# Vector-engine prologue of the adaLN attention and FFN kernel: order of the masked-weight chunks, their low parts and the first two conditioned tiles

A Trainium2 kernel in raw Bass, reviewed for correctness before it was run.

## The reference

~~~python
import numpy as np
import jax
import jax.numpy as jnp
def _softmax(x, axis=-1):
    return jax.nn.softmax(x, axis=axis)
def _gelu(x):
    return jax.nn.gelu(x, approximate=True)
def _silu(x):
    return jax.nn.silu(x)
def _sigmoid(x):
    return jax.nn.sigmoid(x)
def _layernorm(x, axis=-1, eps=1e-05):
    m = jnp.mean(x, axis=axis, keepdims=True)
    v = jnp.var(x, axis=axis, keepdims=True)
    return (x - m) / jnp.sqrt(v + eps)
def _scatter_add(tgt, idx, src, axis=0):
    return tgt.at[idx].add(src)
def _segment_sum(src, seg, n):
    return jax.ops.segment_sum(src, seg, n)
kernel_name = 'mk_adaln_attn_ffn_d1_seqx_r8_8e0554'
def setup_inputs(seed: int=0):
    np.random.seed(seed)
    _w = jnp.asarray
    def _rec_inputs():
        import jax
        import jax.numpy as jnp
        _rk = jax.random.key(seed)
        x = -0.000125 + 0.9999 * jax.random.normal(jax.random.fold_in(_rk, 1), (32, 32, 512), jnp.float32)
        _lenS = 32 - jax.random.randint(jax.random.fold_in(_rk, 7), (32,), 0, max(1, 32 // 4) + 1, jnp.int32)
        _lenS2 = 32 - jax.random.randint(jax.random.fold_in(_rk, 8), (32,), 0, max(1, 32 // 4) + 1, jnp.int32)
        cond_128 = 0.0061147 + 1.02565 * jax.random.normal(jax.random.fold_in(_rk, 11), (32, 128), jnp.float32)
        fside_S_0 = -0.022604 + 0.987366 * jax.random.normal(jax.random.fold_in(_rk, 12), (32,), jnp.float32)
        return (x, cond_128, fside_S_0)
    x, cond_128, fside_S_0 = _rec_inputs()
    def _L0_cond_setup():
        import jax, jax.numpy as jnp
        import numpy as np
        K = 8
        T = 1.0
        D_EMBD = 128
        IN_C = 32
        OUT_C = 32
        BS = 32
        H = 512
        HID = 128
        key = jax.random.key(seed)
        ks = jax.random.split(key, 10)
        s = lambda fan_in: 1.0 / np.sqrt(fan_in)
        return {'x': jax.random.normal(ks[0], (BS, IN_C, H), dtype=jnp.float32), 'embedding': jax.random.normal(ks[1], (BS, D_EMBD), dtype=jnp.float32), 'W0': jax.random.normal(ks[2], (D_EMBD, HID), dtype=jnp.float32) * s(D_EMBD), 'b0': jnp.zeros((HID,), dtype=jnp.float32), 'W1': jax.random.normal(ks[3], (HID, HID), dtype=jnp.float32) * s(HID), 'b1': jnp.zeros((HID,), dtype=jnp.float32), 'W2': jax.random.normal(ks[4], (HID, K), dtype=jnp.float32) * s(HID), 'b2': jnp.zeros((K,), dtype=jnp.float32), 'weight': jax.random.normal(ks[5], (K, OUT_C, IN_C, 1), dtype=jnp.float32) * s(IN_C), 'bias_k': jax.random.normal(ks[6], (K, OUT_C), dtype=jnp.float32) * 0.1}
    _L0_cond_all = _L0_cond_setup()
    _L0_cond_in = {k: v for k, v in _L0_cond_all.items() if k in ('W0', 'b0', 'W1', 'b1', 'W2', 'b2', 'weight', 'bias_k')}
    del _L0_cond_all
    def _L0_attn_setup():
        import math
        import jax, jax.numpy as jnp
        import numpy as np
        IN_F, OUT_F, HID = (512, 512, 512)
        WINDOW, STRIPES = (6, 3)
        def make_sparse_mask(n_in=IN_F, n_out=OUT_F, window=WINDOW, stripes=STRIPES):
            m = np.zeros((n_in, n_out), dtype=np.float32)
            stride = int(math.sqrt(n_in))
            for k in range(stripes):
                ps = stride * k
                for i in range(0, n_in, window):
                    m[ps + i:ps + i + window, i:i + window] = 1.0
            mb = m.astype(bool)
            return jnp.asarray((mb | mb.T).astype(np.float32))
        key = jax.random.key(seed)
        k1, k2, k3, k4 = jax.random.split(key, 4)
        scale = 1.0 / math.sqrt(IN_F)
        x = jax.random.normal(k1, (8, 96, IN_F), dtype=jnp.float32)
        w1 = jax.random.normal(k2, (HID, IN_F), dtype=jnp.float32) * scale
        w2 = jax.random.normal(k3, (OUT_F, HID), dtype=jnp.float32) * scale
        b2 = jax.random.normal(k4, (OUT_F,), dtype=jnp.float32) * scale
        return {'x': x, 'w1': w1, 'w2': w2, 'b2': b2, 'sparse_mask': make_sparse_mask()}
    _L0_attn_all = _L0_attn_setup()
    _L0_attn_in = {k: v for k, v in _L0_attn_all.items() if k in ('w1', 'w2', 'b2', 'sparse_mask')}
    del _L0_attn_all
    def _L0_cond2_setup():
        import jax, jax.numpy as jnp
        import numpy as np
        from jax import lax
        N, C_IN, L = (32, 32, 512)
        C_OUT, K, GROUPS = (32, 9, 4)
        C_DIM, PAD, STRIDE = (128, 4, 1)
        key = jax.random.key(seed)
        k1, k2, k3, k4, k5 = jax.random.split(key, 5)
        x = jax.random.normal(k1, (N, C_IN, L), dtype=jnp.float32)
        c = jax.random.normal(k2, (N, C_DIM), dtype=jnp.float32)
        weight = jax.random.normal(k3, (C_OUT, C_IN // GROUPS, K), dtype=jnp.float32)
        c_weight = jax.random.normal(k4, (C_OUT, C_DIM), dtype=jnp.float32)
        bias = jax.random.normal(k5, (C_OUT,), dtype=jnp.float32)
        return {'x': x, 'c': c, 'weight': weight, 'c_weight': c_weight, 'bias': bias}
    _L0_cond2_all = _L0_cond2_setup()
    _L0_cond2_in = {k: v for k, v in _L0_cond2_all.items() if k in ('weight', 'c_weight')}
    del _L0_cond2_all
    def _L0_ffn_setup():
        import jax, jax.numpy as jnp
        import numpy as np
        import math
        B, S, IN, OUT = (4, 256, 512, 512)
        E, R, K = (8, 64, 128)
        SCALE = 64.0 / 64.0
        MULTIPLIER = 1.0
        key = jax.random.key(seed)
        ks = jax.random.split(key, 6)
        return {'x': jax.random.normal(ks[0], (B, S, IN), jnp.float32), 'W_org': jax.random.normal(ks[1], (OUT, IN), jnp.float32) * 0.02, 'lora_down': jax.random.normal(ks[2], (E, IN, R), jnp.float32) * 0.02, 'lora_up': jax.random.normal(ks[3], (E, R, OUT), jnp.float32) * 0.02, 'lora_keys': jax.random.normal(ks[4], (E, K), jnp.float32), 'Wq': jax.random.normal(ks[5], (K, IN), jnp.float32) * 0.02}
    _L0_ffn_all = _L0_ffn_setup()
    _L0_ffn_in = {k: v for k, v in _L0_ffn_all.items() if k in ('W_org', 'lora_down', 'lora_up', 'lora_keys', 'Wq')}
    del _L0_ffn_all
    return {'x': x, 'cond_128': cond_128, 'fside_S_0': fside_S_0, 'L0_cond_W0': _L0_cond_in['W0'], 'L0_cond_b0': _L0_cond_in['b0'], 'L0_cond_W1': _L0_cond_in['W1'], 'L0_cond_b1': _L0_cond_in['b1'], 'L0_cond_W2': _L0_cond_in['W2'], 'L0_cond_b2': _L0_cond_in['b2'], 'L0_cond_weight': _L0_cond_in['weight'], 'L0_cond_bias_k': _L0_cond_in['bias_k'], 'L0_attn_w1': _L0_attn_in['w1'], 'L0_attn_w2': _L0_attn_in['w2'], 'L0_attn_b2': _L0_attn_in['b2'], 'L0_attn_sparse_mask': _L0_attn_in['sparse_mask'], 'L0_cond2_weight': _L0_cond2_in['weight'], 'L0_cond2_c_weight': _L0_cond2_in['c_weight'], 'L0_ffn_W_org': _L0_ffn_in['W_org'], 'L0_ffn_lora_down': _L0_ffn_in['lora_down'], 'L0_ffn_lora_up': _L0_ffn_in['lora_up'], 'L0_ffn_lora_keys': _L0_ffn_in['lora_keys'], 'L0_ffn_Wq': _L0_ffn_in['Wq']}
def reference(x, cond_128, fside_S_0, L0_cond_W0, L0_cond_b0, L0_cond_W1, L0_cond_b1, L0_cond_W2, L0_cond_b2, L0_cond_weight, L0_cond_bias_k, L0_attn_w1, L0_attn_w2, L0_attn_b2, L0_attn_sparse_mask, L0_cond2_weight, L0_cond2_c_weight, L0_ffn_W_org, L0_ffn_lora_down, L0_ffn_lora_up, L0_ffn_lora_keys, L0_ffn_Wq):
    import jax
    import jax.numpy as jnp
    def _L0_cond_ref(x, embedding, W0, b0, W1, b1, W2, b2, weight, bias_k):
        import jax, jax.numpy as jnp
        import numpy as np
        K = 8
        T = 1.0
        D_EMBD = 128
        IN_C = 32
        OUT_C = 32
        BS = 32
        H = 512
        HID = 128
        h = jax.nn.gelu(embedding @ W0 + b0, approximate=False)
        h = jax.nn.gelu(h @ W1 + b1, approximate=False)
        att = jax.nn.softmax((h @ W2 + b2) / T, axis=-1)
        agg_w = jnp.einsum('bk,koi->boi', att, weight[..., 0])
        agg_b = att @ bias_k
        out = jnp.einsum('boi,bih->boh', agg_w, x) + agg_b[:, :, None]
        return out
    def _L0_attn_ref(x, w1, w2, b2, sparse_mask):
        import math
        import jax, jax.numpy as jnp
        import numpy as np
        IN_F, OUT_F, HID = (512, 512, 512)
        WINDOW, STRIPES = (6, 3)
        def make_sparse_mask(n_in=IN_F, n_out=OUT_F, window=WINDOW, stripes=STRIPES):
            m = np.zeros((n_in, n_out), dtype=np.float32)
            stride = int(math.sqrt(n_in))
            for k in range(stripes):
                ps = stride * k
                for i in range(0, n_in, window):
                    m[ps + i:ps + i + window, i:i + window] = 1.0
            mb = m.astype(bool)
            return jnp.asarray((mb | mb.T).astype(np.float32))
        attn = jnp.einsum('ds,td->st', w1, w2) * sparse_mask
        y = jnp.einsum('bds,st->bdt', x, attn) + b2
        return jax.nn.gelu(y, approximate=False)
    def _L0_cond2_ref(x, c, weight, c_weight, bias):
        import jax, jax.numpy as jnp
        import numpy as np
        from jax import lax
        N, C_IN, L = (32, 32, 512)
        C_OUT, K, GROUPS = (32, 9, 4)
        C_DIM, PAD, STRIDE = (128, 4, 1)
        out = lax.conv_general_dilated(x, weight, window_strides=(STRIDE,), padding=[(PAD, PAD)], dimension_numbers=('NCH', 'OIH', 'NCH'), feature_group_count=GROUPS)
        ctx = jnp.einsum('nd,od->no', c, c_weight)
        out = out + ctx[:, :, None] + bias[None, :, None]
        return out
    def _L0_ffn_ref(x, W_org, lora_down, lora_up, lora_keys, Wq):
        import jax, jax.numpy as jnp
        import numpy as np
        import math
        B, S, IN, OUT = (4, 256, 512, 512)
        E, R, K = (8, 64, 128)
        SCALE = 64.0 / 64.0
        MULTIPLIER = 1.0
        base = jnp.einsum('bsi,oi->bso', x, W_org)
        q = jnp.einsum('bi,ki->bk', x.mean(axis=1), Wq)
        scores = jnp.einsum('bk,ek->be', q, lora_keys) / math.sqrt(K)
        coeffs = jax.nn.softmax(scores, axis=-1)
        h = jnp.einsum('bsi,eir->bser', x, lora_down)
        delta = jnp.einsum('be,bser,ero->bso', coeffs, h, lora_up)
        return base + delta * (SCALE * MULTIPLIER)
    x = x + _L0_attn_ref(_L0_cond_ref(x, cond_128, L0_cond_W0, L0_cond_b0, L0_cond_W1, L0_cond_b1, L0_cond_W2, L0_cond_b2, L0_cond_weight, L0_cond_bias_k), L0_attn_w1, L0_attn_w2, L0_attn_b2, L0_attn_sparse_mask)
    x = x + _L0_ffn_ref(_L0_cond2_ref(x, cond_128, L0_cond2_weight, L0_cond2_c_weight, fside_S_0), L0_ffn_W_org, L0_ffn_lora_down, L0_ffn_lora_up, L0_ffn_lora_keys, L0_ffn_Wq)
    return x
_drawn_inputs = setup_inputs
def setup_inputs(seed=0):
    import zlib
    import numpy as np
    out = dict(_drawn_inputs(seed))
    spreads = {'L0_cond_b0': (0.0, 0.8), 'L0_cond_b1': (0.0, 0.8), 'L0_cond_b2': (0.0, 0.8)}
    factors = {'L0_cond_W0': 6.85,
     'L0_cond_W1': 6.385,
     'L0_cond_W2': 5.921,
     'L0_cond_bias_k': 8.0,
     'L0_attn_b2': 4.471}
    for name, (base, spread) in spreads.items():
        noise = np.random.default_rng([zlib.crc32(name.encode()), seed]).standard_normal(out[name].shape)
        drawn = base * np.exp(spread * noise) if base else spread * noise
        out[name] = jnp.asarray(drawn.astype(out[name].dtype))
    for name, factor in factors.items():
        out[name] = (out[name] * factor).astype(out[name].dtype)
    return out
~~~

## The kernel before

This version passed the check below.

Parts that the change does not touch are left out, as marked.

~~~python
from contextlib import ExitStack
import concourse.bass as bass
from concourse import mybir
ALU = mybir.AluOpType
ACT = mybir.ActivationFunctionType
AX = mybir.AxisListType
F32 = mybir.dt.float32
F32R = mybir.dt.float32r
P = 128
B, C, L = 32, 32, 512
NT = B * C // P
BT = P // C
Q = L // P
KC, TAPS, GROUPS, PAD = 8, 9, 4, 4
E, R = 8, 64
RC = R // Q
HID = 128
PG = C // GROUPS
RP = P // PG
M = L // RP
EDGE = TAPS - 1 - PAD
TG = 2
NG = NT // TG
NH = 2
BG = TG * BT
NTG = TG * P
ROUTER_SCALE = 1.0 / (C * float(P) ** 0.5)
_PACK = [("emb_t", B), ("w0", HID), ("b0", 1), ("w1", HID), ("b1", 1), ("w2", KC), ("b2", KC),
         ("keys_t", E), ("ctx_w_t", C), ("ctx_bias", GROUPS)]
_CONST = [("eye", B), ("batch_rows", P), ("batch_tile", NT), ("own_block", BT)]
# ... lines 31 to 36 left out
PACK, PACK_N = columns(_PACK)
CONST, CONST_N = columns(_CONST)
def adaln_attn_ffn(nc, x, small, const, bias_k, kernels_k, attn_w1, attn_w2t, mask, attn_b2, wq, conv_w, edge_w,
                   ffn_w, lora_down, lora_up, out):
    with ExitStack() as ctx:
        def sb(name, shape, dt=F32):
            return ctx.enter_context(nc.sbuf_tensor(name, shape, dt))
        def sem(name):
            return ctx.enter_context(nc.semaphore(name))
# ... lines 46 to 117 left out
        ER = EDGE * PG
# ... lines 119 to 122 left out
        spilled = nc.dram_tensor("spilled", (NT, RP, P, M), F32, kind="Internal").ap()
# ... lines 124 to 131 left out
        bank = [ctx.enter_context(nc.psum_tensor(f"bank{i}", [P, L], F32)) for i in range(8)]
# ... lines 133 to 298 left out
                nc.scalar.activation(table_dummy[:, n:n + 1], ones[0:1, 0:1], func)
            act.wait_ge(ones_ok, 1)
            load_table(ACT.Gelu, 0)
            def w1_part(d):
                act.wait_ge(w1_in[d], 16)
                nc.scalar.copy(w1_hi[:, d, :], w1_raw[:, d, :]).then_inc(w1_hi_ok, 1)
            w1_part(0)
            act.wait_ge(small_in, 16)
            act.wait_ge(mlp_mm, 1)
            nc.scalar.activation(h1[:, :], h1_ps, ACT.Gelu, bias=part("b0")).then_inc(gelus, 1)
            act.wait_ge(mlp_mm, 2)
            nc.scalar.activation(h2[:, :], h2_ps, ACT.Gelu, bias=part("b1")).then_inc(gelus, 1)
            w1_part(1)
            load_table(ACT.Exp, 1)
            w1_part(2)
            act.wait_ge(soft, 3)
            nc.scalar.activation(att_exp[:, :], logits[:, :], ACT.Exp, accum_out=att_sum[:, :]).then_inc(att_exp_ok, 1)
            w1_part(3)
            load_table(ACT.Gelu, 2)
            def hi_of_s(q):
                act.wait_ge(s_then_y, q + 1)
                nc.scalar.copy(s_hi[:, q, :], s32[:, q % 2, :]).then_inc(s_hi_ok, 1)
            def hi_of_cond(t, u, slot_used):
                act.wait_ge(cond_biased, t + 1)
                if slot_used:
                    act.wait_ge(y_mm, t - 1)
                nc.scalar.copy(cond_hi_sb[:, u], cond32[:, u]).then_inc(cond_hi, 1)
            def gelu(t, u, used):
                act.wait_ge(s_then_y, t + Q + 1)
                act.wait_ge(mix_then_x1, used)
                nc.scalar.activation(gelu_sb[:, u, :], y32[:, u, :], ACT.Gelu).then_inc(gelus, 1)
            hi_of_s(0)
            act.wait_ge(bias_mm, 1)
            for v in range(2):
                nc.scalar.copy(mix_bias[:, v * NT // 2:(v + 1) * NT // 2, :],
                                      bias_ps[v][:, :].rearrange("p (t n) -> p t n", n=P)).then_inc(bias_ok, 1)
            hi_of_s(1)
            hi_of_cond(0, 0, False)
            hi_of_s(2)
            hi_of_cond(1, 1, False)
            hi_of_s(3)
            gelu(0, 0, 1)
            with act.Fori(0, NT // 2 - 2) as q:
                for k, u in ((q * 2 + 1, 1), (q * 2 + 2, 0)):
                    hi_of_cond(k + 1, 1 - u, True)
                    act.wait_ge(down_in, 16)
                    nc.scalar.copy(down_hi[:, bass.ds(k - 1, 1), :], down_raw[:, bass.ds(k - 1, 1), :]).then_inc(down_hi_ok, 1)
                    gelu(k, u, k)
            def main_hi_part(g, slot_used):
                act.wait_ge(main_in, g * TG * 16 + TG * 16)
                if slot_used:
                    act.wait_ge(conv_mm, g * 2)
                nc.scalar.copy(main_hi, main32[:, :, :]).then_inc(prep_hi, 1)
            def edge_hi_parts():
                nc.scalar.copy(edge_view(0, 1), main_view(main32, P - ER, 0)).then_inc(prep_hi, 1)
                nc.scalar.copy(edge_view(ER, 0), main_view(main32, 0, 1)).then_inc(prep_hi, 1)
            def hi_of_z(g, slot_used):
                act.wait_ge(zt_ok, g * TG + TG)
                if slot_used:
                    act.wait_ge(base_mm, g)
                for v in range(2):
                    own = slice(2 * v, 2 * v + 2)
                    nc.scalar.copy(z_hi_sb[:, own, :], z32[:, own, :]).then_inc(z_hi, 1)
            def router_exps(g):
                act.wait_ge(router_step, g * 3 + 2)
                nc.scalar.activation(router_exp[:, :], router_ps[0:BG, 0:E], ACT.Exp, bias=router_bias[:, :],
                                     scale=ROUTER_SCALE, accum_out=router_sum[:, :]).then_inc(router_exp_ok, 1)
            def hi_of_h(g, slot_used):
                if slot_used:
                    act.wait_ge(out_mm, g * TG)
                for v in range(2):
                    act.wait_ge(h_ok, g * 2 + v + 1)
                    nc.scalar.copy(h_hi_sb[:, 2 * v:2 * v + 2], h32[:, 2 * v:2 * v + 2]).then_inc(h_hi, 1)
            def hi_parts(raw, hi, there, done, chunks=range(Q)):
                act.wait_ge(there, 16)
                for d in chunks:
                    nc.scalar.copy(hi[:, d, :], raw[:, d, :]).then_inc(done, 1)
            k = NT - 3
            main_hi_part(0, False)
            hi_of_cond(k + 1, 0, True)
            act.wait_ge(zeros_ok, 1)
            edge_hi_parts()
            gelu(k, 1, k)
            hi_of_cond(k + 2, 1, True)
            hi_parts(ffn_raw, ffn_hi, ffn_in, ffn_hi_ok)
            hi_of_z(0, False)
            gelu(k + 1, 0, k + 1)
            hi_parts(up_raw, up_hi, up_in, up_hi_ok, (0, 1))
            gelu(NT - 1, 1, NT - 1)
            router_exps(0)
            main_hi_part(1, True)
            edge_hi_parts()
            hi_parts(up_raw, up_hi, up_in, up_hi_ok, (2, 3))
            hi_of_h(0, False)
            with act.Fori(1, NG - 1) as g:
                hi_of_z(g, True)
                router_exps(g)
                main_hi_part(g + 1, True)
                edge_hi_parts()
                hi_of_h(g, True)
            hi_of_z(NG - 1, True)
            router_exps(NG - 1)
            hi_of_h(NG - 1, True)
        @block.vector
        def _(dve):
            def w_parts(d):
                dve.wait_ge(w2_in[d], 16)
                nc.vector.tensor_copy(w2_hi[:, d, :], w2_raw[:, d, :]).then_inc(w2_hi_ok, 1)
                dve.wait_ge(w1_hi_ok, d + 1)
                nc.vector.tensor_tensor(w1_lo[:, d, :], w1_raw[:, d, :], w1_hi[:, d, :].bitcast(F32),
                                        ALU.subtract).then_inc(w1_lo_ok, 1)
            dve.wait_ge(small_in, 16)
            nc.vector.tensor_copy(ctx_w_rep[:, :, :, :],
                                  part("ctx_w_t").rearrange("p (g o) -> p g o", g=GROUPS).unsqueeze(2).broadcast_to([P, GROUPS, RP, PG])
                                  ).then_inc(ctx_terms, 1)
            w_parts(0)
            w_parts(1)
            dve.wait_ge(mlp_mm, 3)
            nc.vector.tensor_tensor(logits[:, :], logits_ps, part("b2", B), ALU.add).then_inc(soft, 1)
            dve.wait_ge(soft, 1)
            nc.vector.tensor_reduce(att_max[:, :], logits[:, :], AX.X, ALU.max).then_inc(soft, 1)
            dve.wait_ge(soft, 2)
            nc.vector.tensor_scalar(logits[:, :], logits[:, :], att_max[:, 0:1], None, ALU.subtract).then_inc(soft, 1)
            w_parts(2)
            dve.wait_ge(att_exp_ok, 1)
            nc.vector.reciprocal(att_inv[:, :], att_sum[:, :]).then_inc(soft, 1)
            dve.wait_ge(soft, 4)
            nc.vector.tensor_scalar(att[:, :], att_exp[:, :], att_inv[:, 0:1], None, ALU.mult).then_inc(soft, 1)
            dve.wait_ge(soft, 5)
            dve.wait_ge(const_in, 16)
            nc.vector.tensor_tensor(att_tiles[:, :, :], att[:, :].unsqueeze(1).broadcast_to([B, NT, KC]),
                                    cpart("batch_tile", B).unsqueeze(2).broadcast_to([B, NT, KC]),
                                    ALU.mult).then_inc(soft, 1)
            w_parts(3)
            dve.wait_ge(ctx_mm, 1)
            nc.vector.tensor_tensor(ctx_sb[:, :, :], ctx_ps.rearrange("p (g b) -> p g b", g=GROUPS),
                                    part("ctx_bias").unsqueeze(2).broadcast_to([P, GROUPS, B]), ALU.add).then_inc(ctx_ok, 1)
            dve.wait_ge(bias_k_in, 16)
            dve.wait_ge(soft, 5)
            nc.vector.tensor_tensor(agg_terms[:, :, :], att[:, :].unsqueeze(1).broadcast_to([B, C, KC]), bias_k_sb[:, :, :],
                                    ALU.mult).then_inc(agg_step, 1)
            dve.wait_ge(agg_step, 1)
            nc.vector.tensor_reduce(agg[:, :], agg_terms[:, :, :], AX.X, ALU.add).then_inc(agg_step, 1)
            dve.wait_ge(agg_step, 2)
            nc.vector.tensor_copy(agg_parts[0:B, :], agg[:, :]).then_inc(agg_ok, 1)
            dve.wait_ge(agg_ok, 1)
            nc.vector.tensor_tensor(agg_parts[B:2 * B, :], agg[:, :], agg_parts[0:B, :].bitcast(F32), ALU.subtract).then_inc(agg_ok, 1)
            dve.wait_ge(att_mm, 1)
            nc.vector.tensor_copy(att_rows[:, :, :], att_rows_ps.rearrange("p (t k) -> p t k", t=NT)).then_inc(mix_step, 1)
            dve.wait_ge(mix_step, 1)
            dve.wait_ge(kernels_in, 16)
            nc.vector.tensor_tensor(mix_prod[:, 0:NH], att_rows[:, 0:NH, :].unsqueeze(2).broadcast_to([P, NH, C, KC]),
                                    kernels_sb[:, :, :].unsqueeze(1).broadcast_to([P, NH, C, KC]),
                                    ALU.mult).then_inc(mix_step, 1)
            dve.wait_ge(mix_step, 2)
            nc.vector.tensor_reduce(mix_rows[:, 0:NH, :], mix_prod[:, 0:NH], AX.X, ALU.add).then_inc(mix_step, 1)
            dve.wait_ge(mix_step, 3)
            nc.vector.tensor_tensor(mix[:, 0:NH], mix_rows[:, 0:NH, :].unsqueeze(3).broadcast_to([P, NH, C, BT]),
                                    cpart("own_block").unsqueeze(1).unsqueeze(1).broadcast_to([P, NH, C, BT]),
                                    ALU.mult).then_inc(mix_ok, 1)
            def bias_cond(t, u, slot_used):
                dve.wait_ge(cond_mm, t + 1)
                if slot_used:
                    dve.wait_ge(cond_hi, t - 1)
                bias = mix_bias[:, bass.ds(t, 1), :].broadcast_to([P, Q, P])
                nc.vector.tensor_tensor(cond32[:, u], cond_ps[u][:, :].rearrange("p (q n) -> p q n", q=Q),
                                        bias, ALU.add).then_inc(cond_biased, 1)
            def lo_of_cond(t, u, slot_used):
                dve.wait_ge(cond_hi, t + 1)
                if slot_used:
                    dve.wait_ge(y_mm, t - 1)
                nc.vector.tensor_tensor(cond_lo_sb[:, u], cond32[:, u], cond_hi_sb[:, u].bitcast(F32),
                                        ALU.subtract).then_inc(cond_lo, 1)
            def bias_y(t, u):
                dve.wait_ge(y_mm, t + 1)
                dve.wait_ge(gelus, t + 1)
                nc.vector.tensor_tensor(y32[:, u, :], y_ps[u][:, :], b2_sb[:, :], ALU.add).then_inc(s_then_y, 1)
            def residual(t, u):
                dve.wait_ge(gelus, t + 3)
                row = x1[:, bass.ds(t, 1), :].rearrange("p t l -> p (t l)")
                nc.vector.tensor_tensor(row, row, gelu_sb[:, u, :], ALU.add).then_inc(mix_then_x1, 1)
            def mask_chunk(q):
                dve.wait_ge(s_mm, q + 1)
                if q >= 2:
                    dve.wait_ge(s_hi_ok, q - 1)
                nc.vector.tensor_tensor(s32[:, q % 2, :], s_ps[q][:, :], mask_sb[:, q, :], ALU.mult).then_inc(s_then_y, 1)
            def lo_of_s(q):
                dve.wait_ge(s_hi_ok, q + 1)
                nc.vector.tensor_tensor(s_lo[:, q, :], s32[:, q % 2, :], s_hi[:, q, :].bitcast(F32),
                                        ALU.subtract).then_inc(s_lo_ok, 1)
            dve.wait_ge(mask_in, 16)
            mask_chunk(0)
            lo_of_s(0)
            mask_chunk(1)
            dve.wait_ge(bias_ok, 2)
            bias_cond(0, 0, False)
            lo_of_s(1)
            lo_of_cond(0, 0, False)
            mask_chunk(2)
            bias_cond(1, 1, False)
            lo_of_s(2)
            mask_chunk(3)
            lo_of_cond(1, 1, False)
            lo_of_s(3)
            dve.wait_ge(b2_in, 16)
            dve.wait_ge(x1_in, 16)
            dve.wait_ge(mix_ok, 1)
            dve.wait_ge(mix_then_x1, 1)
            bias_y(0, 0)
            def step(k, u):
                bias_cond(k + 1, 1 - u, True)
                residual(k - 1, 1 - u)
                lo_of_cond(k + 1, 1 - u, True)
                bias_y(k, u)
            def main_lo_part(g, slot_used):
                dve.wait_ge(prep_hi, g * 3 + 1)
                if slot_used:
                    dve.wait_ge(conv_mm, g * 2)
                nc.vector.tensor_tensor(main_lo, main32[:, :, :], main_hi.bitcast(F32), ALU.subtract).then_inc(prep_lo, 1)
            def edge_lo_parts(g):
                dve.wait_ge(prep_lo, g * 3 + 1)
                nc.vector.tensor_copy(edge_view(2 * ER, 1), main_view(main_lo, P - ER, 0).bitcast(F32)).then_inc(prep_lo, 1)
                nc.vector.tensor_copy(edge_view(3 * ER, 0), main_view(main_lo, 0, 1).bitcast(F32)).then_inc(prep_lo, 1)
            with dve.Fori(0, NT // 2 - 2) as q:
                step(q * 2 + 1, 1)
                step(q * 2 + 2, 0)
            def z_parts(g, slot_used):
                for v in range(2):
                    dve.wait_ge(conv_mm, g * 2 + v + 1)
                    own = slice(2 * v, 2 * v + 2)
                    nc.vector.tensor_tensor(z_nat[:, own], z_ps[v][:, :].rearrange("p (g b m) -> p g b m", g=2, m=M),
                                            ctx_sb[:, own, bass.ds(g * BG, BG)].unsqueeze(3).broadcast_to([P, 2, BG, M]),
                                            ALU.add).then_inc(z_ok, 1)
                dve.wait_ge(z_ok, g * 2 + 2)
                if slot_used:
                    dve.wait_ge(z_hi, g * 2)
                for u in range(TG):
                    nc.vector.transpose(z32[:, :, u * P:(u + 1) * P].rearrange("p q (o c) -> p c q o", o=PG),
                                        z_nat[:, :, u * BT:(u + 1) * BT, :]).then_inc(zt_ok, 1)
                if slot_used:
                    dve.wait_ge(base_mm, g)
                for v in range(2):
                    own = slice(2 * v, 2 * v + 2)
                    dve.wait_ge(z_hi, g * 2 + v + 1)
                    nc.vector.tensor_tensor(z_lo_sb[:, own, :], z32[:, own, :], z_hi_sb[:, own, :].bitcast(F32), ALU.subtract).then_inc(z_lo, 1)
                dve.wait_ge(zt_ok, g * TG + TG)
                if slot_used:
                    dve.wait_ge(router_mm, g)
                nc.vector.tensor_reduce(zsum[:, :, :].rearrange("p q (u b) -> p (q u) b", u=TG),
                                        z32.rearrange("p q (u o b) -> p (q u) b o", u=TG, b=BT), AX.X, ALU.add).then_inc(zsum_ok, 1)
            def router(g):
                dve.wait_ge(router_mm, g + 1)
                nc.vector.tensor_reduce(router_max[:, :], router_ps[0:BG, 0:E], AX.X, ALU.max).then_inc(router_step, 1)
                dve.wait_ge(router_step, g * 3 + 1)
                nc.vector.tensor_scalar(router_bias[:, :], router_max[:, :], -ROUTER_SCALE, None, ALU.mult).then_inc(router_step, 1)
                dve.wait_ge(router_exp_ok, g + 1)
                nc.vector.reciprocal(router_inv[:, :], router_sum[:, :]).then_inc(router_step, 1)
                dve.wait_ge(router_step, g * 3 + 3)
                nc.vector.tensor_scalar(coef[:, :, :], router_exp[:, :].unsqueeze(2).broadcast_to([BG, E, RC]), router_inv[:, 0:1], None, ALU.mult).then_inc(coef_ok, 1)
            def h_parts(g, slot_used):
                dve.wait_ge(coef_mm, g + 1)
                nc.vector.tensor_copy(coef_rows[:, :, :], coef_ps.unsqueeze(1).broadcast_to([P, 2, BG])).then_inc(coef_rows_ok, 1)
                dve.wait_ge(coef_rows_ok, g + 1)
                for v in range(2):
                    dve.wait_ge(h_mm, g * 2 + v + 1)
                    if slot_used and v == 0:
                        dve.wait_ge(h_hi, g * 2)
                    nc.vector.tensor_tensor(h32[:, 2 * v:2 * v + 2].rearrange("p q (u o b) -> p (q u) o b", u=TG, b=BT),
                                            h_ps[v][:, :].rearrange("p (q o b) -> p q o b", o=C, b=BT),
                                            coef_rows[:, :, :].rearrange("p q (u b) -> p (q u) b", u=TG)
                                            .unsqueeze(2).broadcast_to([P, 2 * TG, C, BT]),
                                            ALU.mult).then_inc(h_ok, 1)
                for v in range(2):
                    dve.wait_ge(h_hi, g * 2 + v + 1)
                    if slot_used and v == 0:
                        dve.wait_ge(out_mm, g * TG)
                    nc.vector.tensor_tensor(h_lo_sb[:, 2 * v:2 * v + 2], h32[:, 2 * v:2 * v + 2],
                                            h_hi_sb[:, 2 * v:2 * v + 2].bitcast(F32), ALU.subtract).then_inc(h_lo, 1)
            def result(g):
                for u in range(TG):
                    dve.wait_ge(out_mm, g * TG + u + 1)
                    row = x1[:, bass.ds(g * TG + u, 1), :].rearrange("p t l -> p (t l)")
                    nc.vector.tensor_tensor(row, out_ps[u][:, :], row, ALU.add).then_inc(out_ok, 1)
            dve.wait_ge(x1_late_in, 16)
            k = NT - 3
            bias_cond(k + 1, 0, True)
            residual(k - 1, 0)
            lo_of_cond(k + 1, 0, True)
            main_lo_part(0, False)
            bias_y(k, 1)
            dve.wait_ge(zeros_ok, 1)
            edge_lo_parts(0)
            bias_cond(k + 2, 1, True)
            residual(k, 1)
            lo_of_cond(k + 2, 1, True)
            dve.wait_ge(ctx_ok, 1)
            dve.wait_ge(cond_lo, NT)
            z_parts(0, False)
            dve.wait_ge(keys_mm, 1)
            nc.vector.tensor_copy(folded_keys[:, :, :], keys_ps.rearrange("p (q e) -> p q e", q=Q)).then_inc(keys_ok, 1)
            bias_y(k + 1, 0)
            residual(k + 1, 0)
            bias_y(NT - 1, 1)
            residual(NT - 1, 1)
            router(0)
            main_lo_part(1, True)
            edge_lo_parts(1)
            h_parts(0, False)
            with dve.Fori(1, NG - 1) as g:
                z_parts(g, True)
                result(g - 1)
                router(g)
                main_lo_part(g + 1, True)
                edge_lo_parts(g + 1)
                h_parts(g, True)
            z_parts(NG - 1, True)
            result(NG - 2)
            router(NG - 1)
            h_parts(NG - 1, True)
            dve.wait_ge(out_mm, NT - 1)
            nc.vector.tensor_tensor(x1[:, NT - 2, :], out_ps[0][:, :], x1[:, NT - 2, :], ALU.add).then_inc(out_ok, 1)
            for v in range(2):
                dve.wait_ge(out_mm, NT + v)
                nc.vector.tensor_tensor(x1[:, NT - 1, half(v)], last_ps[v][:, half(v)],
                                        x1[:, NT - 1, half(v)], ALU.add).then_inc(out_ok, 1)
        @block.tensor
        def _(pe):
            def three(dst, lhs_hi, lhs_lo, rhs_hi, rhs_lo, first, last):
                pe.matmul(dst, lhs_hi, rhs_hi, start=first, stop=False)
                pe.matmul(dst, lhs_hi, rhs_lo, start=False, stop=False)
                return pe.matmul(dst, lhs_lo, rhs_hi, start=False, stop=last)
            def s_part(q, d):
                return three(s_ps[q][:, :], w1_hi[:, d, q * P:(q + 1) * P], w1_lo[:, d, q * P:(q + 1) * P],
                             w2_hi[:, d, :], w2_lo[:, d, :], d == 0, d == Q - 1)
            def s_wait(d):
                for s in (w1_hi_ok, w1_lo_ok, w2_hi_ok, w2_lo_ok):
                    pe.wait_ge(s, d + 1)
            def cond(t, u, bank_used):
                pe.wait_ge(x_slot_in[u], t * 8 - u * 8 + 16)
                if bank_used:
                    pe.wait_ge(cond_biased, t - 1)
                rhs = mix[:, bass.ds(t, 1)].rearrange("p t o b -> p (t o b)")
                for q in range(Q):
                    mm = pe.matmul(cond_ps[u][:, q * P:(q + 1) * P], x_slot[:, u, q * P:(q + 1) * P], rhs,
                                   start=True, stop=True)
                mm.then_inc(cond_mm, 1)
            def y(t, u, s_is_new=False):
                pe.wait_ge(cond_hi, t + 1)
                pe.wait_ge(cond_lo, t + 1)
                pe.wait_ge(s_then_y, t + Q - 1)
                for q in range(Q):
                    if s_is_new:
                        pe.wait_ge(s_hi_ok, q + 1)
                        pe.wait_ge(s_lo_ok, q + 1)
                    mm = three(y_ps[u][:, :], cond_hi_sb[:, u, q, :], cond_lo_sb[:, u, q, :], s_hi[:, q, :], s_lo[:, q, :],
                               q == 0, q == Q - 1)
                mm.then_inc(y_mm, 1)
            def keep_warm(n):
                for _ in range(n):
                    pe.matmul(s_ps[0][:, 0:P], ones[:, :], ones[:, :], start=True, stop=True)
            pe.wait_ge(ones_ok, 1)
            keep_warm(7)
            pe.wait_ge(small_in, 16)
            pe.matmul(h1_ps, part("w0"), part("emb_t"), start=True, stop=True).then_inc(mlp_mm, 1)
            keep_warm(2)
            pe.wait_ge(gelus, 1)
            pe.matmul(h2_ps, part("w1"), h1[:, :], start=True, stop=True).then_inc(mlp_mm, 1)
            def s_kind(lhs, rhs, q, first):
                pe.matmul(s_ps[q][:, :], lhs[:, 0, q * P:(q + 1) * P], rhs[:, 0, :], start=first, stop=False)
            pe.wait_ge(w1_hi_ok, 1)
            pe.wait_ge(w2_hi_ok, 1)
            for q in range(Q):
                s_kind(w1_hi, w2_hi, q, True)
                if q == 1:
                    pe.wait_ge(gelus, 2)
                    pe.matmul(logits_ps, h2[:, :], part("w2"), start=True, stop=True).then_inc(mlp_mm, 1)
            pe.wait_ge(w1_lo_ok, 1)
            for q in range(Q):
                s_kind(w1_lo, w2_hi, q, False)
            pe.wait_ge(w2_lo_ok, 1)
            for q in range(Q):
                s_kind(w1_hi, w2_lo, q, False)
            pe.wait_ge(ctx_terms, 1)
            for g in range(GROUPS):
                mm = pe.matmul(ctx_ps[:, g * B:(g + 1) * B], ctx_w_rep[:, g].rearrange("p r o -> p (r o)"), part("emb_t"),
                               start=True, stop=True)
            mm.then_inc(ctx_mm, 1)
            pe.wait_ge(soft, 6)
            pe.wait_ge(const_in, 16)
            pe.matmul(att_rows_ps, cpart("batch_rows", B), att_tiles[:, :, :].rearrange("b t k -> b (t k)"),
                      start=True, stop=True).then_inc(att_mm, 1)
            s_wait(1)
            for q in range(Q):
                s_part(q, 1)
            for q in range(Q):
                for d in range(2, Q):
                    if q == 0:
                        s_wait(d)
                    mm = s_part(q, d)
                mm.then_inc(s_mm, 1)
                if q == 0:
                    pe.wait_ge(bias_terms, 1)
                    pe.wait_ge(ones_r_ok, 1)
                    pe.wait_ge(mix_step, 1)
# ... lines 703 to 825 left out
def kernel(**inputs):
# ... lines 827 to 850 left out
    small = {
        "emb_t": a["cond_128"].T, "w0": a["L0_cond_W0"], "b0": a["L0_cond_b0"][:, None], "w1": a["L0_cond_W1"],
        "b1": a["L0_cond_b1"][:, None], "w2": a["L0_cond_W2"], "b2": repeat(a["L0_cond_b2"]),
        "keys_t": a["L0_ffn_lora_keys"].T, "ctx_w_t": a["L0_cond2_c_weight"].T, "ctx_bias": np.tile(a["fside_S_0"].reshape(GROUPS, PG).T, (RP, 1)),
    }
    p, b = np.arange(P), np.arange(B)
    const = {
        "eye": rows_of(np.tile(np.eye(B, dtype=f), (2, 1))),
# ... lines 859 to 902 left out
    args = [nc.dram_tensor(k, v.shape, mybir.dt.from_np(v.dtype), kind="ExternalInput").ap() for k, v in arrays.items()]
    out = nc.dram_tensor("out", (NT, P, L), F32, kind="ExternalOutput").ap()
# ... lines 905 to 909 left out
~~~

## The change

The prologue turns the four masked chunks of the attention weight product into high and low parts while the first two conditioned tiles are biased and split. The new order issues `mask_chunk(3)` right after `bias_cond(1, 1)`, so the Scalar engine can start `hi_of_s(3)` sooner. `lo_of_s(2)` and `lo_of_s(3)` then follow back to back, and `lo_of_cond(1, 1)`, which only the second tile needs, comes last.

~~~diff
--- before.py
+++ after.py
@@ -495,12 +495,12 @@
             lo_of_s(1)
             lo_of_cond(0, 0, False)
             mask_chunk(2)
             bias_cond(1, 1, False)
+            mask_chunk(3)
             lo_of_s(2)
-            mask_chunk(3)
+            lo_of_s(3)
             lo_of_cond(1, 1, False)
-            lo_of_s(3)
             dve.wait_ge(b2_in, 16)
             dve.wait_ge(x1_in, 16)
             dve.wait_ge(mix_ok, 1)
             dve.wait_ge(mix_then_x1, 1)
~~~

## The check

The check is the build for the chip, then a run in the instruction-level simulator with its race detector on. The run must end, and the outputs must be finite and agree with the reference within bounds. The ways it can end:

A. it passes
B. a data race: two accesses to the same memory (SBUF, PSUM or DRAM) that nothing orders, a PSUM bank conflict among them
C. a semaphore race: a wait that different increments can meet, or an increment or clear that is not ordered with a wait and can change what the wait sees
D. deadlock or hang: instructions wait on each other for ever, whether the build finds the cycle, the simulator stops, or the run times out
E. NaN or inf turns up in an output or on the way
F. wrong values: finite, but they differ from the reference by more than the check allows
G. a read of memory that was never written or still holds another tile's data, or an access out of bounds
H. the build refuses the kernel: no space, an operand or instruction that the hardware rules do not allow, or a check of the builder such as low-precision accumulation
I. the chip stops the program with an error

## The review, before the run

The new Vector order is mask 0, lo 0, mask 1, bias_cond 0, lo 1, lo_of_cond 0, mask 2, bias_cond 1, mask 3, lo 2, lo 3, lo_of_cond 1. No operand, shape or wait value changes.

**`s32`, two slots (`q % 2`).** Chunk 3 shares slot 1 with chunk 1.
- The Scalar reader of chunk 1 is covered: `mask_chunk(3)` runs `dve.wait_ge(s_hi_ok, q - 1)`, which is 2, and `hi_of_s(1)` makes the second increment.
- The Vector reader, `lo_of_s(1)`, still stands earlier in the same queue.
- `lo_of_s(2)` reads slot 0, which `mask_chunk(3)` does not touch, so moving it behind chunk 3 loses no data.

**The place that deserves least trust** is that write-after-read on slot 1.
- Before the change, `lo_of_s(2)` stood in front of chunk 3 and waited for `s_hi_ok` 3. That needs `s_then_y` 3 from `mask_chunk(2)`, which is queued after `lo_of_s(1)`. A semaphore path therefore lay between the reader and the writer.
- Now the waits in between are `cond_hi` 1, `s_mm` 3, `s_hi_ok` 1, `cond_mm` 2, `s_mm` 4 and `s_hi_ok` 2. No visible one follows from the end of `lo_of_s(1)`, so only Vector program order remains.
- That should be enough. The Trainium skill's page "VectorE: DVE Perf Modes" describes an in-order engine whose next op starts after the previous one's pipe empties, though it adds that a next op that is not held starts earlier. The same-engine hazard it measures is a read after a write.
- In two places the kernel's style agrees. It waits on its own semaphores for read-after-write (`soft`, `agg_step`, `zt_ok`, `prep_lo`), while in `bias_cond` and at the `h32` write its reuse waits name only other engines. `bias_cond` waits for `cond_hi` and not `cond_lo`, and the `h32` write waits for `h_hi` and not `h_lo`.
- Those other reuses do have incidental semaphore paths, so they do not prove that the detector accepts bare program order. A strict detector would report this pair.

**Read-after-write on `s32`.** `lo_of_s(3)` waits for `s_hi_ok` 4. `hi_of_s(3)` waits for `s_then_y` 4, which is the completion of `mask_chunk(3)`. `lo_of_s(2)` is ordered the same way with 3 and 3. Both are safe.

**Deadlock.**
- The Scalar order is hi_of_s 0, bias copies, hi_of_s 1, hi_of_cond 0, hi_of_s 2, hi_of_cond 1, hi_of_s 3.
- Chunk 3 needs only `s_hi_ok` 2. `hi_of_cond(1, 1)` needs `cond_biased` 2, which is still issued before chunk 3. `hi_of_s(3)` then needs `s_then_y` 4, already issued when `lo_of_s(3)` waits. No cycle is visible.
- `lo_of_s(2)` now sits behind `s_mm` 4. The PE consumer is `y(0, 0, True)`, one call that also needs `s_lo_ok` 4, so even in the old order it could not precede the fourth `s_mm`.
- `y(1, 1)` needs `cond_lo` 2, and `bias_y(0, 0)` needs `y_mm` 1 and `gelus` 1. `lo_of_cond(1, 1)` comes before both `bias_y` calls in the queue.

**Semaphore counts.** `s_then_y` still rises for masks 0 to 3 and then for `bias_y`. `s_lo_ok` still rises in chunk order and `cond_lo` in tile order, each from one engine. No wait can be met by a different chunk than before.

**`cond32` reuse.**
- `bias_cond(2, 0)` follows `lo_of_cond(0, 0)` with the `s_hi_ok` 4 wait between them.
- `bias_cond(3, 1)` follows `lo_of_cond(1, 1)`. `residual(0, 0)` waits for `gelus` 3, which depends on `bias_y(0, 0)`, queued after `lo_of_cond(1, 1)`. Both are safe.

**PSUM.** `mask_chunk(3)` reads `s_ps[3]` after `s_mm` 4. The `y` waits `s_then_y >= t + Q - 1` count the same increments, so any bank shared between `s_ps` and `y_ps` is released as before.

**Numerics and uninitialised reads.** Every subtraction takes the same pair of high part and fp32 source. All four `s_lo` chunks and both `cond_lo_sb` slots are written before the PE waits pass.

Chances: A 0.70, B 0.22, C 0.02, D 0.03, E 0.005, F 0.015, G 0.005, H 0.003, I 0.002.

Forecast: A

## The result

The version failed with a data race.

~~~text
RaceCondition: Single-core race (core 0)
WRITE(s32) without proper synchronization with prior op READ(s32) which is DVE instruction #29, but this WRITE is only synchronized with DVE instructions through #28.
Prior Instruction I-530 : DVE TensorTensor wait:S[s_hi_ok]>=2 out=[dt.float32r@s_lo_set+512:[[2048, 128], [1, 512]]] in=[dt.float32@s32_set+512:[[1024, 128], [1, 512]], dt.float32@s_hi_set+512:[[2048, 128], [1, 512]]] op=AluOpType.subtract  update:S[s_lo_ok]++1
Current Instruction I-540 : DVE TensorTensor wait:S[s_hi_ok]>=2 out=[dt.float32@s32_set+512:[[1024, 128], [1, 512]]] in=[dt.float32@bank3_set:[[512, 128], [1, 512]], dt.float32@mask_sb_set+1536:[[2048, 128], [1, 512]]] op=AluOpType.mult  update:S[s_then_y]++1
~~~

## The repair

A later version passed the same check. Against the failing version:

~~~diff
--- before.py
+++ after.py
@@ -475,18 +475,19 @@
                 nc.vector.tensor_tensor(y32[:, u, :], y_ps[u][:, :], b2_sb[:, :], ALU.add).then_inc(s_then_y, 1)
             def residual(t, u):
                 dve.wait_ge(gelus, t + 3)
                 row = x1[:, bass.ds(t, 1), :].rearrange("p t l -> p (t l)")
                 nc.vector.tensor_tensor(row, row, gelu_sb[:, u, :], ALU.add).then_inc(mix_then_x1, 1)
             def mask_chunk(q):
                 dve.wait_ge(s_mm, q + 1)
                 if q >= 2:
                     dve.wait_ge(s_hi_ok, q - 1)
+                    dve.wait_ge(s_lo_ok, q - 1)
                 nc.vector.tensor_tensor(s32[:, q % 2, :], s_ps[q][:, :], mask_sb[:, q, :], ALU.mult).then_inc(s_then_y, 1)
             def lo_of_s(q):
                 dve.wait_ge(s_hi_ok, q + 1)
                 nc.vector.tensor_tensor(s_lo[:, q, :], s32[:, q % 2, :], s_hi[:, q, :].bitcast(F32),
                                         ALU.subtract).then_inc(s_lo_ok, 1)
             dve.wait_ge(mask_in, 16)
             mask_chunk(0)
             lo_of_s(0)
             mask_chunk(1)
~~~

## Why

The fault is a write-after-read on slot 1 of `s32`, with both instructions on the Vector engine. Chunks 1 and 3 share that slot through `s32[:, q % 2, :]`.

The two instructions in the message follow from their operands. I-530 reads `s32` at +512 and writes `s_lo` at +512, so it is `lo_of_s(1)`. I-540 writes `s32` at +512 from `bank3_set` and `mask_sb` at +1536, so it is `mask_chunk(3)`.

Counting the Vector block from its top, up to the first mask, gives 24 instructions: 1 for `ctx_w_rep`, 8 in the four `w_parts`, 3 for `logits` and `att_max`, 3 for `att_inv`, `att` and `att_tiles`, 1 for `ctx_sb`, 4 for `agg`, and 4 for `att_rows` and `mix`. Then come:

- mask 0 as #25, lo 0 as #26, mask 1 as #27
- `bias_cond(0, 0)` as #28 and `lo_of_s(1)` as #29
- `lo_of_cond(0, 0)` as #30, mask 2 as #31, `bias_cond(1, 1)` as #32, mask 3 as #33

This count agrees with the tool's #29.

The "through #28" can be derived as well. `lo_of_cond(0, 0)` waits for `cond_hi` 1. The Scalar engine raises that after `act.wait_ge(cond_biased, t + 1)`, and `bias_cond(0, 0)`, #28, raises `cond_biased`. The wait inside `mask_chunk(3)`, `dve.wait_ge(s_hi_ok, q - 1)` with the value 2, reaches less far. It proves that `hi_of_s(1)` ended, and so that `mask_chunk(1)`, #27, ended. I-530 itself waits for the same `s_hi_ok` 2, so this value says nothing about the end of I-530. I-530's own increment is of `s_lo_ok`, and the Vector block never waits for it.

In the earlier order `lo_of_s(2)` stood before `mask_chunk(3)`. It waits for `s_hi_ok` 3, which `hi_of_s(2)` raises after `s_then_y` 3, the end of `mask_chunk(2)`, #31. That covered #29 by accident. Moving `mask_chunk(3)` in front of `lo_of_s(2)` removed this path. The other swap, of `lo_of_s(3)` and `lo_of_cond(1, 1)`, has no part in the fault, and the diff of the repair leaves it alone.

The repair keeps the new order and adds one line under `if q >= 2:`, namely `dve.wait_ge(s_lo_ok, q - 1)`. For chunk 3 the value is 2. In the code shown `s_lo_ok` is raised only by `lo_of_s`, in chunk order, so 2 means that `lo_of_s(1)` has completed. It is a true ordering of reader before writer, not a way round the checker.

The wait cannot deadlock, since `lo_of_s(1)` stands earlier in the same queue. For chunk 2 the added wait, of value 1, is redundant: `lo_of_s(1)` has already waited for `s_hi_ok` 2, which implies the end of #27 and hence of `lo_of_s(0)`, #26.

The tool stopped at its first report, so the failing run does not show whether later instructions were ordered. The repaired version passed with the order unchanged, so nothing else in the new order needed repair to pass the check. Whether the new order saves time is not shown.

## On a chip

Harm on a chip is unlikely, but nothing shown settles it. The Trainium skill's page "VectorE: DVE Perf Modes" measures a same-engine read after write with no semaphore as unsafe, and says that one intervening Vector op removes that hazard, while here three Vector instructions stand between the read and the write. No page cited and no run shown measures a same-engine write after read, so that program order suffices is an inference.

## The review in hindsight

The review found the exact pair, saw that the move of `lo_of_s(2)` had removed the semaphore path, and wrote that "only Vector program order remains". It then forecast a pass, with 0.22 on B.

The step that went wrong is "That should be enough." It rested on how the chip's queue behaves, while the check is a race detector that counts which Vector instructions a waited semaphore has proved complete. The second support, "its reuse waits name only other engines", was weakened by the review's own remark that those reuses have incidental paths.

One more step would have shown how far the proof reaches, though not whether the detector accepts program order. Of the waits the review listed, `cond_hi` 1 reaches furthest in the visible code, to `bias_cond(0, 0)`, which stands directly before `lo_of_s(1)`. The proof ends one instruction short. No line in the code closed this suspicion, and no reuse had been shown to pass on program order alone.

## What to carry to other kernels

When instructions on one engine are reordered, list for each reused buffer the last reader on each engine and the next writer, and find the semaphore wait that proves each reader complete, even when reader and writer run on the same engine. A wait in the instruction that was moved away may have been the only proof, so an earlier pass does not clear the new order. In this run the detector did not accept program order alone on the Vector engine for a write after a read; wait for the reader's own completion semaphore, as the repair does with `s_lo_ok`.
